# A change to a kernel

A Trainium2 kernel in raw Bass. Each change is traced through the code before it is run; then its result is given, and at the end why.

## The inputs

From the reference program:

~~~python
kernel_name = 'mk_metaformer_d2_conv_nhwc512_r4_b62b75'
~~~

The reference program's inputs, by name, type and shape:

~~~text
x: float32 [2, 16, 64, 128]
L0_conv_pos_bias: float32 [8, 64, 7]
L0_conv_W_qkv: float32 [128, 384]
L0_conv_W_out: float32 [128, 128]
L0_ffn_gate_w: float32 [8, 128]
L0_ffn_gate_b: float32 [8]
L0_ffn_sw1: float32 [2, 512, 128]
L0_ffn_sb1: float32 [2, 512]
L0_ffn_sw2: float32 [2, 128, 512]
L0_ffn_sb2: float32 [2, 128]
L0_ffn_rw1: float32 [8, 512, 128]
L0_ffn_rb1: float32 [8, 512]
L0_ffn_rw2: float32 [8, 128, 512]
L0_ffn_rb2: float32 [8, 128]
L1_conv_mask: float32 [1, 16, 1, 64, 64]
L1_conv_Wq: float32 [128, 128]
L1_conv_bq: float32 [128]
L1_conv_Wk: float32 [128, 128]
L1_conv_bk: float32 [128]
L1_conv_Wv: float32 [128, 128]
L1_conv_bv: float32 [128]
L1_conv_Wp: float32 [128, 128]
L1_conv_bp: float32 [128]
L1_conv_pos_bias: float32 [8, 64, 64]
L1_ffn_gate_w: float32 [8, 128]
L1_ffn_base_w1: float32 [8, 256, 128]
L1_ffn_spline_w1: float32 [8, 256, 128, 8]
L1_ffn_scaler_w1: float32 [8, 256, 128]
L1_ffn_base_w2: float32 [8, 256, 128]
L1_ffn_spline_w2: float32 [8, 256, 128, 8]
L1_ffn_scaler_w2: float32 [8, 256, 128]
L1_ffn_base_w3: float32 [8, 128, 256]
L1_ffn_spline_w3: float32 [8, 128, 256, 8]
L1_ffn_scaler_w3: float32 [8, 128, 256]
~~~

## The kernel

This version passes the check below. Parts that the changes do not touch are left out, as marked.

~~~python
from contextlib import ExitStack
import concourse.bass as bass
import numpy as np
from concourse import mybir
F32 = mybir.dt.float32
U32 = mybir.dt.uint32
F32R = mybir.dt.float32r
I32 = mybir.dt.int32
ACT = mybir.ActivationFunctionType
ALU = mybir.AluOpType
X = mybir.AxisListType.X
P = 128
TOKENS = 2048
TILES = TOKENS // P
GROUP = 4
TURNS = TILES // GROUP
HEADS = 8
DK = 16
PAIRS = HEADS // 2
BLK = 64
# ... lines 21 to 23 left out
EXPERTS = 8
SHARED = 2
FF0 = 512
CH0 = FF0 // P
ROW0 = 2 * FF0 + CH0
FF1 = 256
CH1 = FF1 // P
BASES = 8
# ... lines 32 to 37 left out
SCAL1 = SCAL12 + CH1 * P
CHOICES = 2
SLOT_TILES = CHOICES * TOKENS // P + EXPERTS - 1
SPARE = P
PAIRED = CHOICES * TILES
# ... lines 43 to 60 left out
    def __init__(self, sem, per_turn, credit=0):
        self.sem, self.per_turn, self.credit = sem, per_turn, credit
# ... lines 63 to 67 left out
    def __init__(self, sem, times=1, unroll=2, before=2):
        self.sem, self.times, self.unroll = sem, times, unroll
# ... lines 70 to 72 left out
    def wait(self, eng, turn, n, part=None):
# ... lines 74 to 76 left out
    def __init__(self, eng, sem, turn=0, per_turn=0, done=0):
        self.eng, self.sem, self.turn, self.per_turn, self.done = eng, sem, turn, per_turn, done
# ... lines 79 to 82 left out
def layer_norm_stats(sb, sem, tag, x_sb, eps, stats=None, arrivals=None):
    taken = stats is not None
    if not taken:
        stats = sb(f"{tag}_stats", [P, TILES, 6])
# ... lines 87 to 110 left out
def attention(nc, sem, tag, x_sb, consts, load, arrived, keys, bias_of, fill, w, eps, next_stats,
              x_stats=None, x_arrivals=None):
    V_BUFFERS = 8
# ... lines 114 to 116 left out
    with ExitStack() as own:
        def sb(name, shape, dt=F32):
            return own.enter_context(nc.sbuf_tensor(f"{tag}_{name}", shape, dt))
        def two(name, shape):
            return [sb(f"{name}{i}", shape) for i in range(2)]
        def ps(name, shape):
            return own.enter_context(nc.psum_tensor(f"{tag}_{name}", shape, F32))
        moments, rstd, stats_vector, stats_scalar = layer_norm_stats(sb, sem, "ln", x_sb, eps, x_stats, x_arrivals)
        xn = two("xn", [P, P])
# ... lines 126 to 168 left out
        added = sem("added")
        measured = sem("measured")
# ... lines 171 to 181 left out
        with nc.Block() as block:
# ... lines 183 to 186 left out
            def _(eng):
# ... lines 188 to 203 left out
                def score(n):
# ... lines 205 to 207 left out
                    for b in range(2):
                        for hp in range(PAIRS):
                            rows = slice(2 * DK * hp, 2 * DK * (hp + 1))
                            mm = eng.matmul(ps_S[:, hp, 0, b * BLK:(b + 1) * BLK],
# ... lines 212 to 215 left out
                def turn_probs(n):
                    after(eng, norm_p, n)
                    after(eng, probsT_ok, n - 1)
                    for hp in range(PAIRS):
                        mm = eng.transpose(ps_P[:, hp, :], weights[n % 2][:, 2 * hp:2 * hp + 2, :], ident)
                    mm.then_inc(probs_turned, 1)
                @stage
                def mix(n):
# ... lines 224 to 228 left out
                    for hp in range(PAIRS):
                        cols = slice(2 * DK * hp, 2 * DK * (hp + 1))
                        for b in range(2):
                            rows = slice(b * BLK, (b + 1) * BLK)
                            for r in range(2):
                                mm = eng.matmul(ps_Z[cols, b, 0, 0:BLK], v[n % V_BUFFERS][rows, r, cols],
# ... lines 235 to 249 left out
            def _(eng):
# ... lines 251 to 265 left out
                def scale_q(n):
                    after(eng, proj, n)
                    after(eng, scored, n - 2)
                    for r in range(2):
                        q = ps_qkv[:, 0, :].rearrange("p (b i) -> p b i", b=2)
                        if bq is not None:
                            ins = eng.activation(q_heads[n % 2][:, :, r, :], q, ACT.Identity, scale=q_scale[:, r:r + 1],
                                                 bias=q_bias[:, r:r + 1])
                        else:
                            ins = eng.activation(q_heads[n % 2][:, :, r, :], q, ACT.Copy, scale=q_scale[:, r:r + 1])
# ... lines 276 to 285 left out
                def copy_v(n):
# ... lines 287 to 290 left out
                    for r in range(2):
                        heads = "p (h r c) -> p h r c"
                        ins = eng.activation(v[n % V_BUFFERS][:, r, :].rearrange(heads, r=2, c=DK)[:, :, r, :],
# ... lines 294 to 314 left out
            def _(eng):
# ... lines 316 to 333 left out
                def add_bp(n):
                    after(eng, normed, n)
                    eng.sem_inc(gate, 1)
                    eng.tensor_tensor(x_sb[:, n, :], x_sb[:, n, :], bp, ALU.add).then_inc(based, 1)
# ... lines 338 to 343 left out
            def _(eng):
# ... lines 345 to 350 left out
                eng.tensor_scalar(q_scale[:, :], half, DK ** -0.5, None, ALU.mult).then_inc(ready, 1)
# ... lines 352 to 384 left out
                def add_out(n):
# ... lines 386 to 388 left out
                    eng.tensor_tensor(x_sb[:, n, :], x_sb[:, n, :], ps_out, ALU.add).then_inc(added, 1)
                @stage
                def measure(n):
                    after(eng, added, n)
                    eng.sem_inc(gate, 1)
                    eng.bn_stats(next_stats[:, n, :], x_sb[:, n, :]).then_inc(measured, 1)
                for i in range(TILES + LAST):
# ... lines 396 to 399 left out
                    measure(i - 7)
                    invert_sums(i - 4)
                    add_bias(i - 2)
                eng.wait_ge(measured, TILES)
def rank_experts(eng, chain, sb, scores, earlier, tag):
# ... lines 405 to 413 left out
    chain.after(eng.tensor_tensor(level[:, :, :, :], level[:, :, :, :], first, ALU.mult))
    chain.after(eng.tensor_tensor(above[:, :, :, :], above[:, :, :, :], level[:, :, :, :], ALU.add))
    chain.after(eng.tensor_reduce(rank[:, :, :], above[:, :, :, :], X, ALU.add))
# ... lines 417 to 468 stand in the diff
    best = sb(f"{tag}_best", [P, CHOICES, TILES])
    level = sb(f"{tag}_level", wide)
    first = sb(f"{tag}_first", [P, TILES])
    others = sb(f"{tag}_others", wide)
    order = smaller_first.unsqueeze(1).to_broadcast(wide)
    for k in range(CHOICES):
        if k == 1:
            chain.after(eng.scalar_tensor_tensor(others[:, :, :], choice[:, 0, :, :], far, scores, ALU.mult, ALU.add))
# ... lines 477 to 479 left out
        chain.after(eng.tensor_tensor(level[:, :, :], level[:, :, :], order, ALU.mult))
# ... lines 481 to 484 left out
def gelu_experts(nc, ctx, x_sb, consts, d, splines, wt, gate, b2, pos1, mask1, s_w, s_small, lane_hot, window_bias,
                 normed_dram, routed_dram, to_clear, stats):
    ident = consts[:, C_ID:C_ID + P]
    with ExitStack() as own:
        def sb(name, shape, dt=F32):
            return own.enter_context(nc.sbuf_tensor(f"f0_{name}", shape, dt))
        def ps(name, shape):
            return own.enter_context(nc.psum_tensor(f"f0_{name}", shape, F32))
        def sem(name):
            return ctx.enter_context(nc.semaphore(f"f0_{name}"))
        ALL = EXPERTS + SHARED
        X_BUFFERS = 6
# ... lines 497 to 499 left out
        moments, rstd, stats_vector, stats_scalar = layer_norm_stats(sb, sem, "ln", x_sb, 1e-5, stats)
        xn = sb("xn", [P, TILES, P])
        nT = sb("nT", [P, TILES, P])
# ... lines 503 to 509 stand in the diff
        goes_on = sb("goes_on", [P, EXPERTS, TILES])
        picked = sb("picked", [P, CHOICES, TILES, EXPERTS])
        base = sb("base", wide)
# ... lines 513 to 516 left out
        before = sb("before", [P, EXPERTS, EXPERTS])
# ... lines 518 to 521 left out
        slot = sb("slot", [P, CHOICES, TILES])
        slot_i = sb("slot_i", [P, CHOICES, TILES], I32)
        lane = sb("lane", [P, CHOICES, TILES])
        begins = sb("begins", [P, CHOICES, TILES])
        in_tile = sb("in_tile", [P, CHOICES, TILES, SLOT_TILES + 1])
        entry = sb("entry", [P, CHOICES, TILES, SLOT_TILES + 1], F32R)
        empty = sb("empty", [P, SLOT_TILES])
        rows = sb("rows", [P, CHOICES, TILES], U32)
        tokens = sb("tokens", [P, SLOT_TILES], U32)
        slot_x = [sb(f"slot_x{i}", [P, P]) for i in range(X_BUFFERS)]
        slot_xT = [sb(f"slot_xT{i}", [P, P]) for i in range(2)]
        wr = [sb(f"wr{i}", [P, ROW0]) for i in range(W_BUFFERS)]
        slot_h = [sb(f"slot_h{i}", [P, CH0, P]) for i in range(2)]
        slot_y = [sb(f"slot_y{i}", [P, P]) for i in range(Y_BUFFERS)]
        ps_up = [ps(f"ps_up{i}", [P, GROUP * P]) for i in range(3)]
        ps_dn = [ps(f"ps_dn{i}", [P, GROUP, P]) for i in range(3)]
        ps_t = ps("ps_t", [P, GROUP, P])
        ps_lists = ps("ps_lists", [P, GROUP * P])
        ps_g, ps_before, ps_total = (ps_lists[:, i * P:(i + 1) * P].rearrange("p (t e) -> p t e", e=EXPERTS)
                                     for i in range(3))
        ps_slots = ps_lists[:, 3 * P:3 * P + SLOT_TILES + 1]
        turning = [ps_t, ps_dn[0]]
        ps_xT = [ps_t[:, 0, :], ps_lists[:, 0:P]]
        ps_h = [p[:, :].rearrange("p (a b) -> p a b", a=CH0) for p in ps_up[0:2]]
        ps_y = [ps_dn[i][:, 0, :] for i in range(2)]
        STEPS = SHARED * TURNS
# ... lines 548 to 557 left out
        mixT_out = sem("mixT_out")
# ... lines 559 to 562 left out
        up = sem("up")
        acted = sem("acted")
        down = sem("down")
        added = sem("added")
        kept = sem("kept")
        in_x = [sem(f"in_x{i}") for i in range(X_BUFFERS)]
        in_w = [sem(f"in_w{i}") for i in range(W_BUFFERS)]
        out_y = [sem(f"out_y{i}") for i in range(Y_BUFFERS)]
        x_turned = sem("x_turned")
        x_copied = sem("x_copied")
        h_summed = sem("h_summed")
        h_ok = sem("h_ok")
        y_summed = sem("y_summed")
        y_ok = sem("y_ok")
        measured = sem("measured")
# ... lines 578 to 585 stand in the diff
                for s in to_clear:
                    eng.sem_clear(s)
                eng.wait_ge(normed, TILES)
                eng.dma_start(normed_dram[0:TOKENS, :].rearrange("(t p) c -> p t c", p=P), xn[:, :, :]).then_inc(kept, 16)
                eng.dma_start(normed_dram[TOKENS:, :], xn[:, 0, :]).then_inc(kept, 16)
                def lot(n):
                    return eng.value_load(lots[0:1, n:n + 1], min_val=SHARED, max_val=ALL - 1)
                def fetch(n):
# ... lines 594 to 597 left out
                    if n < W_BUFFERS:
                        eng.dma_start(wr[b][:, :], d["experts0"][bass.ds(now, 1), :, :]).then_inc(in_w[b], 16)
                        return
                    eng.wait_ge(y_summed, n - W_BUFFERS + 1)
                    with eng.If(now != lot(n - W_BUFFERS)):
                        eng.dma_start(wr[b][:, :], d["experts0"][bass.ds(now, 1), :, :]).then_inc(in_w[b], 16)
                    with eng.Else():
                        eng.sem_inc(in_w[b], 16)
                def store(n):
                    if n >= 0:
                        eng.wait_ge(y_ok, n + 1)
# ... lines 609 to 627 stand in the diff
                for g in range(TURNS + 1):
                    if g >= 1:
                        eng.wait_ge(turned_out, g)
                    if g < TURNS:
                        for t in range(GROUP):
                            eng.wait_ge(normed, g * GROUP + t + 1)
                            mm = eng.transpose(turning[g % 2][:, t, :], xn[:, g * GROUP + t, :], ident)
                        mm.then_inc(turned, 1)
                    if g >= 1:
                        for t in range((g - 1) * GROUP, g * GROUP):
                            mm = eng.matmul(ps_g[:, t, :], nT[:, t, :], gate[:, 0:EXPERTS], start=True, stop=True)
                mm.then_inc(gated, 1)
                def go_up(s):
                    a, g = divmod(s, TURNS)
                    eng.wait_ge(s_w[a], 16)
                    for c in range(CH0):
                        i = s * CH0 + c
                        if i >= 3:
                            eng.wait_ge(acted, i + 1 - 3)
                        eng.matmul(ps_up[i % 3][:, :], wt[a][:, c * P:(c + 1) * P],
                                   nT[:, g * GROUP:(g + 1) * GROUP, :], start=True, stop=True).then_inc(up, 1)
                def go_down(s):
                    a, g = divmod(s, TURNS)
                    eng.wait_ge(acted, (s + 1) * CH0)
                    if s >= 3:
                        eng.wait_ge(added, s - 2)
                    for t in range(GROUP):
                        for c in range(CH0):
                            mm = eng.matmul(ps_dn[s % 3][:, t, :], hid[s % 2][:, c, t * P:(t + 1) * P],
                                            wt[a][:, FF0 + c * P:FF0 + (c + 1) * P],
                                            start=(c == 0), stop=(c == CH0 - 1))
                    mm.then_inc(down, 1)
                def turn_mix(g):
                    eng.wait_ge(mixed, 1)
                    if g >= 1:
                        eng.wait_ge(mixT_out, g)
                    for t in range(GROUP):
                        mm = eng.transpose(ps_t[0:ALL, t, :], mix[:, g * GROUP + t, :], ident)
                    mm.then_inc(mixT_mm, 1)
                def output_biases(g):
                    s = STEPS + g
                    eng.wait_ge(mixT_out, g + 1)
                    eng.wait_ge(added, s - 2)
                    for t in range(GROUP):
                        mm = eng.matmul(ps_dn[s % 3][:, t, :], mixT[:, g * GROUP + t, :], b2[:, :],
                                        start=True, stop=True)
                    mm.then_inc(down, 1)
                def count():
                    eng.wait_ge(chosen_ok, 1)
                    eng.matmul(ps_before, consts[:, C_UPPER:C_UPPER + P], chosen[:, :, :], start=True, stop=True)
                    eng.matmul(ps_total, consts[:, C_ONES:C_ONES + P], chosen[:, :, :], start=True, stop=True)\
                       .then_inc(counted, 1)
                def list_slots():
                    for i in range(PAIRED):
                        k, t = divmod(i, TILES)
                        eng.wait_ge(hot, i + 1)
                        mm = eng.matmul(ps_slots, lane_hot[:, k, t, :], entry[:, k, t, :],
                                        start=(i == 0), stop=(i == PAIRED - 1))
                    mm.then_inc(listed, 1)
                for s in range(TURNS):
# ... lines 688 to 692 left out
                go_down(TURNS - 1)
                list_slots()
                def turn_x(n):
                    if n < SLOT_TILES:
                        eng.wait_ge(in_x[n % X_BUFFERS], 16 * (n // X_BUFFERS + 1))
                        if n >= 2:
                            eng.wait_ge(x_copied, n - 1)
                        eng.transpose(ps_xT[n % 2], slot_x[n % X_BUFFERS][:, :], ident).then_inc(x_turned, 1)
                def slot_up(n):
                    if n < SLOT_TILES:
# ... lines 703 to 707 left out
                        for c in range(CH0):
                            mm = eng.matmul(ps_h[n % 2][:, c, :], wr[b][:, c * P:(c + 1) * P], slot_xT[n % 2][:, :],
                                            start=True, stop=True)
                        mm.then_inc(h_summed, 1)
                def slot_down(n):
                    if n >= 0:
# ... lines 714 to 716 left out
                        for c in range(CH0):
                            mm = eng.matmul(ps_y[n % 2], slot_h[n % 2][:, c, :],
                                            wr[n % W_BUFFERS][:, FF0 + c * P:FF0 + (c + 1) * P],
                                            start=(c == 0), stop=(c == CH0 - 1))
                        mm.then_inc(y_summed, 1)
                eng.wait_ge(acted, TURNS * CH0)
                for n in range(2):
                    turn_x(n)
                eng.wait_ge(added, TURNS)
                for n in range(SLOT_TILES + 1):
                    slot_up(n)
                    turn_x(n + 2)
                    slot_down(n - 1)
                eng.wait_ge(h_ok, SLOT_TILES)
                for s in range(TURNS, STEPS + 1):
                    if s < STEPS:
                        go_up(s)
                    if s == TURNS:
                        eng.wait_ge(y_ok, SLOT_TILES)
                    else:
                        go_down(s - 1)
                        turn_mix(s - 1 - TURNS)
                for g in range(TURNS):
                    output_biases(g)
            @block.scalar
            def _(eng):
                stats_scalar(eng)
                for g in range(TURNS):
                    eng.wait_ge(turned, g + 1)
                    eng.activation(nT[:, g * GROUP:(g + 1) * GROUP, :], turning[g % 2][:, :, :], ACT.Copy)\
# ... lines 747 to 750 left out
                def gelus(s):
                    a = s // TURNS
                    if s >= 2:
                        eng.wait_ge(down, s - 1)
                    for c in range(CH0):
                        i = s * CH0 + c
# ... lines 757 to 759 left out
                def copy_mix(g):
                    eng.wait_ge(mixT_mm, g + 1)
                    eng.activation(mixT[:, g * GROUP:(g + 1) * GROUP, :], ps_t[0:ALL, :, :], ACT.Copy)\
                       .then_inc(mixT_out, 1)
                for s in range(TURNS):
                    gelus(s)
                def copy_x(n):
                    if n < SLOT_TILES:
                        eng.wait_ge(x_turned, n + 1)
# ... lines 769 to 771 left out
                def slot_gelu(n):
                    if n < SLOT_TILES:
                        b = n % W_BUFFERS
                        eng.wait_ge(h_summed, n + 1)
                        if n >= 2:
                            eng.wait_ge(y_summed, n - 1)
                        for c in range(CH0):
                            ins = eng.activation(slot_h[n % 2][:, c, :], ps_h[n % 2][:, c, :], ACT.Gelu,
                                                 bias=wr[b][:, 2 * FF0 + c:2 * FF0 + c + 1])
                        ins.then_inc(h_ok, 1)
                def copy_y(n):
                    if n >= 0:
                        b = n % Y_BUFFERS
                        eng.wait_ge(y_summed, n + 1)
# ... lines 786 to 788 left out
                for n in range(2):
                    copy_x(n)
                for n in range(SLOT_TILES + 1):
# ... lines 792 to 797 stand in the diff
                        copy_mix(s - 1 - TURNS)
                copy_mix(TURNS - 1)
            @block.gpsimd
            def _(eng):
                def gather(n):
                    if n < SLOT_TILES:
                        if n >= X_BUFFERS:
                            eng.wait_ge(x_turned, n - X_BUFFERS + 1)
                        eng.sem_inc(gate_sem, 1)
                        eng.indirect_dma_start(out=slot_x[n % X_BUFFERS][:, :], out_offset=None, in_=normed_dram,
                                               in_offset=bass.IndirectOffsetOnAxis(ap=tokens[:, n:n + 1], axis=0))\
                           .then_inc(in_x[n % X_BUFFERS], 16)
                def gather_back(m):
                    b = m % X_BUFFERS
                    t, k = divmod(m, CHOICES)
                    if m >= X_BUFFERS:
                        eng.wait_ge(measured, m - X_BUFFERS + 1)
                    eng.sem_inc(gate_sem, 1)
                    eng.indirect_dma_start(out=slot_x[b][:, :], out_offset=None, in_=routed_dram,
                                           in_offset=bass.IndirectOffsetOnAxis(ap=rows[:, k, t:t + 1], axis=0))\
                       .then_inc(in_x[b], 16)
                eng.wait_ge(kept, 32)
                eng.wait_ge(tokens_ok, 1)
                for n in range(SLOT_TILES):
                    gather(n)
                eng.wait_ge(tokens_ok, 2)
                eng.wait_ge(x_turned, SLOT_TILES)
                for b in range(Y_BUFFERS):
                    eng.wait_ge(out_y[b], 16 * len(range(b, SLOT_TILES, Y_BUFFERS)))
                for m in range(PAIRED):
                    gather_back(m)
            @block.vector
            def _(eng):
# ... lines 831 to 835 left out
                eng.tensor_scalar(smaller_first[:, :], starts[:, 0:EXPERTS], -1.0, float(EXPERTS * P), ALU.mult, ALU.add)
                stats_vector(eng)
                for t in range(TILES):
                    eng.tensor_scalar(xn[:, t, :], x_sb[:, t, :], moments[:, t, 0:1], rstd[:, t:t + 1],
                                      ALU.subtract, ALU.mult).then_inc(normed, 1)
                splines.prepare(eng, 0)
# ... lines 842 to 852 left out
                choice, weight = top_two(eng, chain, sb, probs[:, :, :], -4.0, smaller_first[:, :], "route")
                eng.tensor_tensor(chosen[:, :, :], choice[:, 0, :, :], choice[:, 1, :, :], ALU.add).then_inc(chosen_ok, 1)
                def add_shared(s):
                    eng.wait_ge(down, s + 1)
                    if s >= 1:
                        eng.wait_ge(added, s)
                    g = s % TURNS
                    at = slice(g * GROUP, (g + 1) * GROUP)
                    eng.tensor_tensor(x_sb[:, at, :], x_sb[:, at, :], ps_dn[s % 3][:, :, :], ALU.add)\
                       .then_inc(added, 1)
# ... lines 863 to 910 left out
                chain.after(eng.tensor_scalar(empty[:, :], found, 0.0, consts[:, C_SPARE:C_END], ALU.is_equal, ALU.mult))
                eng.scalar_tensor_tensor(tokens[:, :], found, -1.0, empty[:, :], ALU.add, ALU.add).then_inc(tokens_ok, 1)
                for s in range(1, TURNS):
                    add_shared(s)
                eng.tensor_copy(rows[:, :, :], slot[:, :, :]).then_inc(tokens_ok, 1)
                eng.tensor_tensor(mix[:, :, SHARED:], chosen[:, :, :], probs[:, :, :], ALU.mult).then_inc(mixed, 1)
                for e in range(1, 4):
                    splines.prepare(eng, e)
                shape = [P, PAIRS, 2, BLK]
                for n in range(WINDOWS // 2):
                    ins = eng.tensor_tensor(window_bias[:, n, :, :].rearrange("p (h b) k -> p h b k", b=2),
# ... lines 922 to 933 stand in the diff
                    xt = x_sb[:, t, :]
                    for k in range(CHOICES):
                        m = CHOICES * t + k
                        b = m % X_BUFFERS
                        eng.wait_ge(in_x[b], 16 * (arrivals[b] + m // X_BUFFERS + 1))
                        if k >= 1:
                            eng.wait_ge(measured, m)
                        eng.scalar_tensor_tensor(xt, slot_x[b][:, :], weight[:, k, t:t + 1], xt, ALU.mult, ALU.add)\
                           .then_inc(measured, 1)
                    eng.wait_ge(measured, CHOICES * (t + 1))
                    ins = eng.bn_stats(stats[:, t, :], x_sb[:, t, :])
                chain.after(ins)
def keep_busy(eng, ps_idle, consts, times):
    for _ in range(times):
        eng.matmul(ps_idle[:, :], consts[:, C_ID:C_ID + P], consts[:, 0:GROUP * P], start=True, stop=True)
def route(nc, ctx, x_sb, consts, d, normed_dram, out, slots, lots, stats):
    ident = consts[:, C_ID:C_ID + P]
    with ExitStack() as own:
        def sb(name, shape, dt=F32):
            return own.enter_context(nc.sbuf_tensor(f"rt_{name}", shape, dt))
        def ps(name, shape):
            return own.enter_context(nc.psum_tensor(f"rt_{name}", shape, F32))
        def sem(name):
            return ctx.enter_context(nc.semaphore(f"rt_{name}"))
        moments, rstd, stats_vector, stats_scalar = layer_norm_stats(sb, sem, "ln", x_sb, 1e-5, stats)
        wide = [P, TILES, EXPERTS]
        xn = sb("xn", [P, TILES, P])
# ... lines 961 to 964 left out
        choice = [sb(f"choice{k}", wide) for k in range(CHOICES)]
# ... lines 966 to 972 left out
        before = sb("before", [P, EXPERTS, EXPERTS])
# ... lines 974 to 1003 left out
        stored = sem("stored")
        s_chain = sem("chain")
        with nc.Block() as block:
            @block.sync
            def _(eng):
                eng.dma_start(gate[:, :], d["gate1"]).then_inc(s_gate, 16)
                eng.dma_start(out[0:TOKENS, :].rearrange("(t p) c -> p t c", p=P), x_sb[:, :, :]).then_inc(stored, 16)
                eng.dma_start(out[TOKENS:, :], x_sb[:, 0, :]).then_inc(stored, 16)
                eng.wait_ge(normed, TILES)
                eng.dma_start(normed_dram[0:TOKENS, :].rearrange("(t p) c -> p t c", p=P), xn[:, :, :])\
                   .then_inc(stored, 16)
                eng.dma_start(normed_dram[TOKENS:, :], xn[:, 0, :]).then_inc(stored, 16)
                eng.wait_ge(stored, 4 * 16)
            @block.tensor
            def _(eng):
                keep_busy(eng, ps_idle, consts, 2)
                eng.wait_ge(s_gate, 16)
                for g in range(TURNS + 1):
                    if g >= 1:
                        eng.wait_ge(turned_out, g)
                    if g < TURNS:
                        for t in range(GROUP):
                            eng.wait_ge(normed, g * GROUP + t + 1)
                            mm = eng.transpose(ps_t[:, t, :], xn[:, g * GROUP + t, :], ident)
                        mm.then_inc(turned, 1)
                    if g >= 1:
                        for t in range((g - 1) * GROUP, g * GROUP):
                            mm = eng.matmul(ps_g[:, t, :], nT[:, t, :], gate[:, :], start=True, stop=True)
                mm.then_inc(gated, 1)
# ... lines 1033 to 1039 left out
                for i in range(PAIRED):
                    k, t = divmod(i, TILES)
                    eng.wait_ge(hot, i + 1)
                    mm = eng.matmul(ps_slots[:, :, :], lane_hot[:, k, t, :], entry[:, k, t, :, :],
# ... lines 1044 to 1055 left out
            def _(eng):
# ... lines 1057 to 1135 left out
                weight = slots[:, :, 1].bitcast(F32)
# ... lines 1137 to 1149 left out
def spline_experts(nc, ctx, consts, ident, normed_dram, out, d, splines, slots, lots):
    with ExitStack() as own:
        def sb(name, shape, dt=F32):
            return own.enter_context(nc.sbuf_tensor(f"kan_{name}", shape, dt))
        def ps(name, shape):
            return own.enter_context(nc.psum_tensor(f"kan_{name}", shape, F32))
        def sem(name):
            return ctx.enter_context(nc.semaphore(f"kan_{name}"))
# ... lines 1158 to 1164 left out
        slot_x = [sb(f"slot_x{i}", [P, P]) for i in range(2)]
# ... lines 1166 to 1194 left out
        in_x, in_12, in_3 = pair("in_x"), pair("in_12", 2), pair("in_3", 2)
# ... lines 1196 to 1206 left out
        FIRST = 2
# ... lines 1208 to 1221 left out
        with nc.Block() as block:
            @block.sync
            def _(eng):
                base = d["experts1"].rearrange("e p r -> (e p) r")
                def fetch_weights(turn, n, prepared, buffer, table, base_buffer, base_table, arrived):
# ... lines 1227 to 1238 left out
                    with eng.Else():
                        eng.sem_inc(arrived.of(n), arrived.each)
                def fetch12(turn, n):
                    if exists(turn, n):
                        px.used.wait(eng, turn, n - 2)
                        eng.sem_inc(gate, 1)
                        at = BASES * 2 * FF1
                        fetch_weights(turn, n, lambda rows: rows, w12[n % 2][:, 0:at], splines.w12_dram,
                                      w12[n % 2][:, at:], lambda rows: rows[:, at:W12], in_12)
                def fetch3(turn, n):
                    if exists(turn, n):
                        ph.used.wait(eng, turn, n - 2)
                        eng.sem_inc(gate, 1)
                        w = w3[n % 2][:, :].rearrange("p (k c) -> p k c", k=CH1)
                        at = BASES * P
                        fetch_weights(turn, n, lambda rows: rows.rearrange("p (k c) -> p k c", k=CH1), w[:, :, 0:at],
                                      splines.w3_dram, w[:, :, at:],
                                      lambda rows: rows[:, W12:].rearrange("p (k c) -> p k c", k=CH1)[:, :, at:], in_3)
                splines.all_stored(eng)
                in_x.wait(eng, 0, 0)
                in_x.wait(eng, 0, 1)
                fetch12(0, 0)
                fetch12(0, 1)
                fetch3(0, 0)
                fetch3(0, 1)
# ... lines 1264 to 1269 left out
            def _(eng):
                for c in (px.turned, px.used, ph.used):
                    c.give_credit(eng)
                def turn_x(turn, n):
                    if exists(turn, n):
                        in_x.wait(eng, turn, n)
                        px.copied.wait(eng, turn, n - 2)
                        eng.transpose(ps_x[n % 2][:, :], slot_x[n % 2][:, :], ident).then_inc(px.turned.sem, 1)
                def layers12(turn, n):
                    if exists(turn, n):
# ... lines 1280 to 1283 left out
                        for m in range(2 * CH1):
                            for c in range(FEAT):
                                rhs = px.f[n % 2][:, c, :] if c < BASES else px.s[n % 2][:, :]
                                at = 2 * c * FF1 + m * P
                                mm = eng.matmul(ps_h[n % 2][:, m, :], w12[n % 2][:, at:at + P], rhs,
                                                start=(c == 0), stop=(c == BASES))
                        mm.then_inc(px.used.sem, 1)
                def layer3(turn, n):
                    if exists(turn, n):
# ... lines 1293 to 1296 left out
                        for i in range(CH1 * FEAT):
# ... lines 1298 to 1300 left out
                            mm = eng.matmul(ps_y[n % 2][:, :], lhs, w3[n % 2][:, i * P:(i + 1) * P],
                                            start=(i == 0), stop=(i == CH1 * FEAT - 1))
                        mm.then_inc(ph.used.sem, 1)
# ... lines 1304 to 1317 left out
            def _(eng):
# ... lines 1319 to 1323 left out
                def spread(part, turn, n):
                    part.copied.wait(eng, turn, n)
                    part.ready.wait(eng, turn, n - 2)
                    for j in range(FOLDS):
                        ins = eng.activation(part.t[n % 2][:, j, :], part.u[n % 2][:, :], ACT.Abs,
                                             bias=biases[:, j:j + 1], scale=KNOTS_PER_UNIT)
                    ins.then_inc(part.spread.sem, 1)
# ... lines 1331 to 1364 left out
                def store(turn, n):
                    if exists(turn, n):
                        ph.used.wait(eng, turn, n)
                        out_y.wait(eng, turn, n - 2)
                        slots_ok.wait(eng, turn, n)
                        eng.activation(y_sb[n % 2][:, :], ps_y[n % 2][:, :], ACT.Copy, scale=slots_y[n % 2][:, 1:2].bitcast(F32))\
                           .then_inc(y_ok.sem, 1)
# ... lines 1372 to 1393 left out
            def _(eng):
# ... lines 1395 to 1404 left out
                def bases(part, turn, n):
# ... lines 1406 to 1414 left out
                    for j in range(FOLDS):
                        ins = eng.scalar_tensor_tensor(part.f[n % 2][:, j, :], part.u[n % 2][:, :],
# ... lines 1417 to 1446 left out
            def _(eng):
                for c in (tokens_ok, slots_ok, out_y):
                    c.give_credit(eng)
                def gather_x(turn, n):
                    if exists(turn, n):
# ... lines 1452 to 1457 left out
                        eng.indirect_dma_start(out=slot_x[n % 2][:, :], out_offset=None, in_=normed_dram,
                                               in_offset=bass.IndirectOffsetOnAxis(ap=tokens_x[n % 2][:, 0:1], axis=0))\
                           .then_inc(in_x.of(n), 16)
# ... lines 1461 to 1464 left out
                def landed_y(turn, n):
                    if exists(turn, n):
                        scattered.wait(eng, turn, n)
                        eng.sem_inc(out_y.sem, 1)
                def scatter_y(turn, n):
                    if exists(turn, n):
                        y_ok.wait(eng, turn, n)
                        slots_ok.wait(eng, turn, n)
                        eng.sem_inc(gate, 1)
# ... lines 1474 to 1489 left out
def build(nc, d, out, stop=9):
    with ExitStack() as ctx:
        def sb(name, shape, dt=F32):
            return ctx.enter_context(nc.sbuf_tensor(name, shape, dt))
        def sem(name):
            return ctx.enter_context(nc.semaphore(name))
        x_sb = sb("x_sb", [P, TILES, P])
        consts = sb("consts", [P, C_END])
        ident = consts[:, C_ID:C_ID + P]
        stats = sb("stats", [P, TILES, 6])
        w0_sb = sb("w0_sb", [P, 4 * P])
        s_x = [sem(f"s_x{g}") for g in range(TURNS)]
# ... lines 1502 to 1511 left out
        routed_dram = nc.dram_tensor("routed_dram", (SLOT_TILES * P, P), F32).ap()
        with nc.sbuf_tensor("lane_hot", [P, CHOICES, TILES, P], F32R) as lane_hot:
# ... lines 1514 to 1518 left out
        splines = SplineWeights(lambda name, shape: prepared.enter_context(nc.sbuf_tensor(f"sw_{name}", shape, F32)),
                                lambda name: sem(f"sw_{name}"), d, w12_dram, w3_dram)
        with ExitStack() as early:
            def early_sb(name, shape):
                return early.enter_context(nc.sbuf_tensor(name, shape, F32))
            wt = [early_sb(f"wt{i}", [P, ROW0]) for i in range(SHARED)]
            gate0 = early_sb("gate0", [P, 2 * EXPERTS])
            b2 = early_sb("b2", [EXPERTS + SHARED, P])
# ... lines 1527 to 1530 left out
            with ExitStack() as own:
# ... lines 1532 to 1534 left out
                def load0(eng):
                    for g in range(TURNS):
                        at = slice(g * GROUP, (g + 1) * GROUP)
                        eng.dma_start(x_sb[:, at, :], d["x"].rearrange("(t p) c -> p t c", p=P)[:, at, :])\
# ... lines 1539 to 1542 left out
                    eng.dma_start(pads0[:, :, :], d["pads0"]).then_inc(s_w0, 16)
                    eng.dma_start(gate0[:, :], d["gate0"]).then_inc(s_small, 16)
                    eng.dma_start(b2[:, :], d["b2"]).then_inc(s_small, 16)
                    eng.dma_start(pos1[:, :, :], d["pos1"]).then_inc(s_small, 16)
# ... lines 1547 to 1553 stand in the diff
                    eng.wait_ge(s_w0, 48)
                def fill0(eng, logits):
                    for lg in logits:
                        eng.tensor_copy(lg[:, :, BLK:BLK + 2 * NEIGH], pads0[:, :, :]).then_inc(filled, 1)
                    eng.wait_ge(filled, len(logits))
                attention(nc, attention_sem, "a0", x_sb, consts, load0, arrived0, BLK + 2 * NEIGH,
                          lambda n: bias0[:, :, :], fill0,
                          {n: w0_sb[:, i * P:(i + 1) * P] for i, n in enumerate(("wq", "wk", "wv", "wo"))}, 1e-6, stats,
                          x_arrivals=s_x)
            gelu_experts(nc, ctx, x_sb, consts, d, splines, wt, gate0, b2, pos1, mask1, s_w, s_small, lane_hot, window_bias,
                         normed_dram, routed_dram, attention_sems.values(), stats)
        with ExitStack() as own:
            w1_sb = own.enter_context(nc.sbuf_tensor("w1_sb", [P, 4 * P + 2], F32))
            bp_row = own.enter_context(nc.sbuf_tensor("bp_row", [P, P], F32))
            bv_col = own.enter_context(nc.sbuf_tensor("bv_col", [P, 1], F32))
            s_w1 = sem("s_w1")
            def load1(eng):
                eng.dma_start(w1_sb[:, :], d["w1"]).then_inc(s_w1, 16)
                eng.dma_start(bp_row[:, :], d["rows1"][:, P:]).then_inc(s_w1, 16)
                eng.dma_start(bv_col[:, :], d["rows1"][0:1, 0:P].rearrange("o p -> p o")).then_inc(s_w1, 16)
            def arrived1(eng):
                eng.wait_ge(s_w1, 48)
            def fill1(eng, logits):
                pass
            w = {n: w1_sb[:, i * P:(i + 1) * P] for i, n in enumerate(("wq", "wk", "wv", "wo"))}
            w |= {"bq": w1_sb[:, 4 * P:4 * P + 1], "bk": w1_sb[:, 4 * P + 1:4 * P + 2],
                  "bv": bv_col[:, :], "bp": bp_row[:, :]}
            attention(nc, attention_sem, "a1", x_sb, consts, load1, arrived1, BLK,
                      lambda n: window_bias[:, n % (WINDOWS // 2), :, :],
                      fill1, w, 1e-6, stats, stats)
        prepared.close()
        route(nc, ctx, x_sb, consts, d, normed_dram, out, slots, lots, stats)
        spline_experts(nc, ctx, consts, ident, normed_dram, out, d, splines, slots, lots)
# ... lines 1587 to 1652 left out
~~~

## The check

Each version is built for the chip and then run in the instruction-level simulator with its race detector on. The run must end, and the outputs must be finite and agree with the reference within bounds. A version can fail by a data race, a semaphore race, a deadlock, NaN or inf, wrong values, a read of memory that it has not written, or a refusal by the build. The simulator fills memory that was never written with NaN and refuses most reads of bytes that still belong to an earlier tile.

## Change 1, to the kernel above

~~~diff
--- before.py
+++ after.py
@@ -417,52 +417,53 @@
     return rank
 class SplineWeights:
     FIRST = BASES * 2 * FF1
+    BUFFERS = 3
     def __init__(self, sb, sem, d, w12_dram, w3_dram):
         self.d, self.w12_dram, self.w3_dram = d, w12_dram, w3_dram
-        self.raw = [sb(f"raw{i}", [P, self.FIRST + CH1 * BASES * P]) for i in range(2)]
-        self.scal = [sb(f"scal{i}", [P, SCAL1]) for i in range(2)]
-        self.loaded = [sem(f"loaded{i}") for i in range(2)]
-        self.stored = [sem(f"stored{i}") for i in range(2)]
-        self.scaled = [sem(f"scaled{i}") for i in range(2)]
-        self.folded = [sem(f"folded{i}") for i in range(2)]
+        self.raw = [sb(f"raw{i}", [P, self.FIRST + CH1 * BASES * P]) for i in range(self.BUFFERS)]
+        self.scal = [sb(f"scal{i}", [P, SCAL1]) for i in range(self.BUFFERS)]
+        self.loaded = [sem(f"loaded{i}") for i in range(self.BUFFERS)]
+        self.stored = [sem(f"stored{i}") for i in range(self.BUFFERS)]
+        self.scaled = [sem(f"scaled{i}") for i in range(self.BUFFERS)]
+        self.folded = [sem(f"folded{i}") for i in range(self.BUFFERS)]
     def load(self, eng, e):
-        a = e % 2
-        if e >= 2:
-            eng.wait_ge(self.stored[a], 32 * (e // 2))
+        a = e % self.BUFFERS
+        if e >= self.BUFFERS:
+            eng.wait_ge(self.stored[a], 32 * (e // self.BUFFERS))
         eng.dma_start(self.raw[a][:, 0:self.FIRST], self.d["experts1"][e, :, 0:self.FIRST]).then_inc(self.loaded[a], 16)
         eng.dma_start(self.raw[a][:, self.FIRST:].rearrange("p (k c) -> p k c", k=CH1),
                       self.d["experts1"][e, :, W12:].rearrange("p (k c) -> p k c", k=CH1)[:, :, 0:BASES * P])\
            .then_inc(self.loaded[a], 16)
         eng.dma_start(self.scal[a][:, :], self.d["scalers1"][e, :, :]).then_inc(self.loaded[a], 16)
     def views(self, e):
-        raw, scal = self.raw[e % 2], self.scal[e % 2]
+        raw, scal = self.raw[e % self.BUFFERS], self.scal[e % self.BUFFERS]
         return (raw[:, 0:self.FIRST].rearrange("p (c o) -> p c o", c=BASES), scal[:, 0:SCAL12],
                 raw[:, self.FIRST:].rearrange("p (k c o) -> p k c o", k=CH1, c=BASES),
                 scal[:, SCAL12:].rearrange("p (k o) -> p k o", k=CH1))
     def prepare(self, eng, e):
-        a = e % 2
+        a = e % self.BUFFERS
         first, scal12, last, scal3 = self.views(e)
-        eng.wait_ge(self.loaded[a], 48 * (e // 2 + 1))
+        eng.wait_ge(self.loaded[a], 48 * (e // self.BUFFERS + 1))
         eng.tensor_tensor(first, first, scal12.unsqueeze(1).to_broadcast([P, BASES, 2 * FF1]), ALU.mult)\
            .then_inc(self.scaled[a], 1)
         eng.tensor_tensor(last, last, scal3.unsqueeze(2).to_broadcast([P, CH1, BASES, P]), ALU.mult)\
            .then_inc(self.scaled[a], 1)
-        eng.wait_ge(self.scaled[a], 2 * (e // 2) + 1)
+        eng.wait_ge(self.scaled[a], 2 * (e // self.BUFFERS) + 1)
         eng.tensor_tensor(first[:, 0:FOLDS, :], first[:, 0:FOLDS, :], first[:, FOLDS:, :], ALU.subtract)\
            .then_inc(self.folded[a], 1)
-        eng.wait_ge(self.scaled[a], 2 * (e // 2) + 2)
+        eng.wait_ge(self.scaled[a], 2 * (e // self.BUFFERS) + 2)
         for k in range(CH1):
             eng.tensor_tensor(last[:, k, 0:FOLDS, :], last[:, k, 0:FOLDS, :], last[:, k, FOLDS:, :],
                               ALU.subtract).then_inc(self.folded[a], 1)
     def store(self, eng, e):
-        a = e % 2
-        eng.wait_ge(self.folded[a], (1 + CH1) * (e // 2 + 1))
+        a = e % self.BUFFERS
+        eng.wait_ge(self.folded[a], (1 + CH1) * (e // self.BUFFERS + 1))
         rows = slice(e * P, (e + 1) * P)
         eng.dma_start(self.w12_dram[rows, :], self.raw[a][:, 0:self.FIRST]).then_inc(self.stored[a], 16)
         eng.dma_start(self.w3_dram[rows, :], self.raw[a][:, self.FIRST:]).then_inc(self.stored[a], 16)
     def all_stored(self, eng):
-        for a in range(2):
-            eng.wait_ge(self.stored[a], 32 * (EXPERTS // 2))
+        for a in range(self.BUFFERS):
+            eng.wait_ge(self.stored[a], 32 * len(range(a, EXPERTS, self.BUFFERS)))
 def top_two(eng, chain, sb, scores, far, smaller_first, tag):
     wide = [P, TILES, EXPERTS]
     choice = sb(f"{tag}_choice", [P, CHOICES, TILES, EXPERTS])
@@ -503,7 +504,7 @@
         probs = sb("probs", wide)
         top = sb("top", [P, TILES])
         mix = sb("mix", [P, TILES, ALL])
-        mixT = sb("mixT", [ALL, TILES, P])
+        mixT = xn[0:ALL, :, :]
         hid = [sb(f"hid{i}", [P, CH0, GROUP * P]) for i in range(2)]
         chosen = sb("chosen", wide)
         smaller_first = sb("smaller_first", [P, EXPERTS])
@@ -578,8 +579,8 @@
         s_chain = sem("chain")
         gate_sem = sem("gate")
         arrivals = [len(range(b, SLOT_TILES, X_BUFFERS)) for b in range(X_BUFFERS)]
-        STORE = {4: 1, 9: 2, 18: 3, 24: 4, 34: 5}
-        LOAD = {9: 3, 14: 4, 23: 5, 29: 6, 38: 7}
+        STORE = {5: 1, 10: 2, 15: 3, 20: 4, 25: 5, 33: 6}
+        LOAD = {10: 4, 15: 5, 20: 6, 25: 7}
         with nc.Block() as block:
             @block.sync
             def _(eng):
@@ -609,19 +610,14 @@
                         eng.dma_start(routed_dram[n * P:(n + 1) * P, :], slot_y[n % Y_BUFFERS][:, :])\
                            .then_inc(out_y[n % Y_BUFFERS], 16)
                 splines.store(eng, 0)
-                splines.load(eng, 2)
+                splines.load(eng, 3)
                 eng.wait_ge(lots_ok, 1)
                 for n in range(W_BUFFERS):
                     fetch(n)
                 for n in range(SLOT_TILES):
                     fetch(n + W_BUFFERS)
                     store(n)
-                    if n in LOAD:
-                        splines.load(eng, LOAD[n])
-                    if n in STORE:
-                        splines.store(eng, STORE[n])
-                for e in (6, 7):
-                    splines.store(eng, e)
+                splines.store(eng, EXPERTS - 1)
             @block.tensor
             def _(eng):
                 eng.wait_ge(s_small, 64)
@@ -792,6 +788,10 @@
                     slot_gelu(n)
                     copy_x(n + 2)
                     copy_y(n - 1)
+                    if n in STORE:
+                        splines.store(eng, STORE[n])
+                    if n in LOAD:
+                        splines.load(eng, LOAD[n])
                 for s in range(TURNS, STEPS):
                     gelus(s)
                     if s >= TURNS + 1:
@@ -922,12 +922,9 @@
                                             pos1[:, :, :].unsqueeze(2).to_broadcast(shape),
                                             mask1[:, 2 * n:2 * n + 2, :].unsqueeze(1).to_broadcast(shape), ALU.add)
                 chain.after(ins)
-                for e in range(4, 7):
+                for e in range(4, EXPERTS):
                     splines.prepare(eng, e)
-                for s in range(TURNS, TURNS + 2):
-                    add_shared(s)
-                splines.prepare(eng, 7)
-                for s in range(TURNS + 2, STEPS + TURNS):
+                for s in range(TURNS, STEPS + TURNS):
                     add_shared(s)
                 eng.wait_ge(added, STEPS + TURNS)
                 for t in range(TILES):
@@ -1547,7 +1544,7 @@
                     eng.dma_start(mask1[:, :, :], d["mask1"]).then_inc(s_small, 16)
                     for i in range(SHARED):
                         eng.dma_start(wt[i][:, :], d["experts0"][i, :, :]).then_inc(s_w[i], 16)
-                    for e in range(2):
+                    for e in range(SplineWeights.BUFFERS):
                         splines.load(eng, e)
                 def arrived0(eng):
                     eng.wait_ge(s_c, 16)
~~~

### Trace

1. Hunks in order.
 - `SplineWeights`: two buffers become `BUFFERS = 3`. This touches `raw`, `scal`, `loaded`, `stored`, `scaled`, `folded`, and every index and threshold.
 - `mixT` becomes `xn[0:ALL, :, :]`.
 - `STORE` and `LOAD` get new tables.
 - Sync: the first reload is expert 3 rather than 2. The tables leave the sync loop, and the tail stores only expert 7.
 - Scalar: the slot loop now runs the tables, store before load.
 - Vector: `prepare(4..7)` runs without a break, then every `add_shared`.
 - `load0`: three initial loads.

2. Buffer map: a=0 holds experts 0, 3, 6; a=1 holds 1, 4, 7; a=2 holds 2, 5. Loads 0, 1, 2 come from `load0`, load 3 from sync, loads 4 to 7 from scalar at n = 10, 15, 20, 25. Stores: 0 on sync; 1, 2, 3, 4, 5, 6 on scalar at n = 5, 10, 15, 20, 25, 33; 7 on sync. Each expert is loaded and stored once.

3. Are reloads early? `load` waits `stored[a] >= 32 * (e // 3)`.
 - e=3: `stored[0]` >= 32, both DMAs of store 0.
 - e=4 at n=10: `stored[1]` >= 32, from store 1 at n=5.
 - e=5 at n=15: `stored[2]` >= 32, from store 2 at n=10.
 - e=6 at n=20: `stored[0]` >= 64, stores 0 and 3.
 - e=7 at n=25: `stored[1]` >= 64, stores 1 and 4.
 
 Each needed store is issued earlier in program order or on sync. The Trainium skill's DMA page says that only the full increment means that the data landed. Each threshold is the total issued by then on that semaphore, so a later DMA cannot fill the count in place of an earlier one. Store 7, which also adds to `stored[1]`, waits on `folded[1]`, which needs load 7.

4. Thresholds in `prepare`: e=7 waits `loaded[1]` >= 144, three loads of 48; `scaled[1]` >= 5, then 6; `folded[1]` reaches 9, and store 7 waits 3 * 3 = 9. For e=5: 96, 3, 4, and `folded[2]` >= 6. These agree. `all_stored` uses `len(range(a, 8, 3))` = 3, 3, 2, so 96, 96, 64, which are the true totals.

5. Can increments from two queues race? `loaded[0]` for e=6 comes from scalar, after `stored[0]` >= 64. That follows `folded[0]` >= 6, which follows the vector wait of 96 in `prepare(3)`. So the earlier wait is met before the later increments begin. `stored[0]` takes 32 from sync, then 32 from scalar; store 3 follows load 3, which waited on the first 32. The increments are chained.

6. Does moving waits to scalar close a cycle? At n=5 scalar waits `folded[1]` >= 3 from `prepare(1)`, which vector reaches after `add_shared(3)`. That needs `down` >= 4, from `go_down(TURNS - 1)`, which tensor issues before the slot loop; its `acted` comes from `gelus(0..3)`, issued by scalar before the slot loop. `prepare(3)` needs load 3, which sync issues right after store 0, and store 0 needs only `prepare(0)`, placed before routing. No wait closes back on n=5.

7. Middle trips: vector `prepare(4)` waits for load 4 at n=10. Scalar reaches n=10 after the work of slots 0 to 10, which uses tensor, scalar, sync fetches and gpsimd gathers. Besides the stores' own waits on `folded`, that loop waits for vector on `added >= TURNS`, `lots_ok >= 1` and `tokens_ok >= 1`, these three all before `prepare(1)`. Store 4 at n=20 needs `prepare(4)`, fed at n=10; store 5 at n=25 is fed at n=15; store 6 at n=33 at n=20. Load 7 at n=25 feeds `prepare(7)`. Sync's store 7 follows all row stores. Every feed precedes its need.

8. Vector now runs `prepare(7)` before `add_shared(4)`. Tensor's `go_down(7)` waits `added` >= 5 and so stalls until then; `prepare(7)` needs only load 7 from n=25, inside the slot loop that tensor has already finished. The stall ends. `ps_dn[1]` and `ps_dn[0]` keep their guards, since `add_shared(s)` still waits `down >= s + 1`.

9. `mixT` on `xn`: is `xn` still being read when `copy_mix(0)` writes partitions 0 to 9? Readers printed are the early transposes on tensor and two DMAs incrementing `kept`. The transposes precede the `mixT_mm` increment on the same in-order engine, and `copy_mix` waits `mixT_mm`. For the DMAs: gpsimd does `eng.wait_ge(kept, 32)` before any `gather`; gathers raise `in_x`; tensor's `turn_x` waits `in_x`; `turn_mix` comes after the slot loop. The chain kept, gather, `in_x`, `mixT_mm`, `copy_mix` is complete, with 32 being both DMAs in full.

10. Is the aliased operand legal? Stationary `mixT[:, t, :]` is 10 partitions by 128, F32, starting at partition 0, as is `b2`. The output of `activation` and its input `ps_t[0:ALL, ...]` both have 10 partitions. Each `copy_mix(g)` trip writes before `output_biases(g)` passes its wait `mixT_out` >= g+1. The slice is a view with the same three dimensions. It closes.

11. Legality on scalar: plain F32 DMAs without cast may be issued from ACT, by the Trainium skill's DMA page. They touch SBUF and DRAM only, and their `wait_ge` on `folded` orders them after vector. No scalar activation touches `raw`.

12. Space: one more buffer costs 6144 * 4 = 24576 bytes of `raw` plus the `SCAL1` row; `mixT` gives back 16 * 128 * 4 = 8192. The growth is not small, but `SCAL12`, `W_BUFFERS`, `WINDOWS` and many tensors stand in lines left out, so no total can be formed. Four added semaphores likewise meet an unseen count.

13. After the kernel's first part, `prepared.close()` frees `raw` before `route`, while stores 5, 6 and 7 are awaited by the printed lines only in `all_stored`. In the version before, stores 6 and 7 stood in the same position with buffers 0 and 1. Whether `route` writes those bytes, and what ends a block, is not printed. Store 6 is now issued from scalar and buffer 2 adds store 5; the printed lines show neither a reuse of their bytes nor a wait that closes it. This remains an open risk, not a finding.

14. Weighing: the counts, table order, waits across queues and alias all close. The riskiest new access is the scalar write into `xn`, closed by `eng.wait_ge(kept, 32)` through the gathers. Left open are space, first met at the build, and then the late stores against `route`. Neither is shown to fail, so the forecast is a pass with moderate confidence.

Verdict before the run: it passes the check (chance of passing: 73 in 100).

### Result

The version failed with a data race.

~~~text
RaceCondition: Single-core race (core 0)
WRITE(rt_gate) without proper synchronization with prior op READ(sw_raw0) that updates sw_stored0 to 96, but this WRITE only waited on sw_stored0 >= 64. Both are SDMA packets (numbered per (queue, engine) ring, over the whole run, in the order their producers registered them): prior is packets on HWDGE queue of Activation (qActDynamicHW) engines 0,1,2,3,4,5,6,7,8,9,10,11,12,13,14,15 (#23 on engine 0); current is packets on HWDGE queue of SP (qSPDynamicHW) engines 0,1,2,3,4,5,6,7,8,9,10,11,12,13,14,15 (#94 on engine 0): different DMA queues, and nothing but a waited semaphore orders packets acr [cut]
Prior Instruction I-4332 : ACT DMACopy out=[dt.float32@w3_dram_set+1572864:[[2048, 128], [1, 2048]]] in=[dt.float32@sw_raw0_set+4096:[[6144, 128], [1, 2048]]] queue=qActDynamicHW mode=Copy oob_is_err=True cce_op=AluOpType.bypass single_packet=False ant_dge_precooked=True  update:S[sw_stored0]+=16
Current Instruction I-6786 :  SP DMACopy out=[dt.float32@rt_gate_set:[[8, 128], [1, 8]]] in=[dt.float32@in_gate1_set:[[8, 128], [1, 8]]] queue=qSPDynamicHW mode=Copy oob_is_err=True cce_op=AluOpType.bypass single_packet=False ant_dge_precooked=True  update:S[rt_s_gate]+=16
~~~

## Trying a fix

Step 13 left this open: store 6's `w3_dram` DMA on the Activation queue takes `sw_stored0` to 96, but SP's `rt_gate` write is ordered only after 64. Store 5's `stored[2]` lacks a wait likewise. Waiting for all three totals before the expert block ends covers both.

~~~diff
--- before.py
+++ after.py
@@ -619,4 +619,5 @@
                     store(n)
                 splines.store(eng, EXPERTS - 1)
+                splines.all_stored(eng)
             @block.tensor
             def _(eng):
~~~

Sync now waits for 96, 96 and 64 before it can reach the `rt_gate` DMA. Stores 5 and 6 come from the scalar slot loop and need nothing after sync's tail, so no cycle appears. No buffer or semaphore is added. Other engines' reuse of the bytes relies on a likely barrier at the block's end. A second fault hidden later in `route` or the spline part is possible but seems less likely. Chance of passing: 88 in 100.

The patched version passed the check.

The run confirms that the wait for 96, 96 and 64 clears the race and brings no deadlock; the patched version was not run on a chip. The patch cures the fault and keeps the whole change. It also waits for store 7, and gives up any overlap of the last stores with sync's loads for attention `a1`. The barrier at the block's end is a guess, but sync's own order needs none. Cover for store 5 was not tested alone.

## Why change 1 failed

The deciding rule is in the message: across DMA queues only a waited semaphore orders packets. The Trainium skill's DMA page agrees. Before the change store 6 sat on sync, the queue of the gate load, and within one ring a later packet's write comes after an earlier packet's read, which likely satisfied the checker. On a chip nothing orders the pair in the failing version either, so corrupted `w3_dram` rows are possible; with an attention layer between them, whether a run would suffer is unclear.

The trace in hindsight. Step 13 reached the place and let it go: "This remains an open risk, not a finding." It leaned on "In the version before, stores 6 and 7 stood in the same position", and although it also noted "Store 6 is now issued from scalar", it did not draw the consequence: the change took store 6 off the queue that it had shared with the gate load.

The printed lines were enough for suspicion to become the forecast. `prepared.close()` stands before `route(...)`, whose first sync instruction writes a fresh SBUF tensor with no wait, and `all_stored` came only in `spline_experts`. Exact overlap of `rt_gate` with `raw0` was not printed, but reuse of freed space was the likely case. The patched version puts that wait at the end of sync's part in `gelu_experts`.

Steps 3 to 5 are right on thresholds, yet they check only reuse by `load`, not reuse by later tensors after the free. Step 5 also miscounts where it says that `stored[0]` takes "32 from sync, then 32 from scalar": stores 3 and 6 are both on scalar, which makes 64 from there, and the 32 left out are those of store 6, which the message names. Step 14 is false where it says that "waits across queues" all close: store 6 on scalar against the gate load on sync does not. It also named the scalar write into `xn` the riskiest new access, and put unseen space ahead of the late stores. The counts in steps 4, 8 and 12 hold on recount.

To carry over. When a change moves a DMA that reads a buffer to the other HWDGE queue (SP or Activation), find who next writes those bytes after the buffer is freed, and require a waited completion semaphore before that write, because order that came from sharing one queue is gone. The exception is a write by a DMA that, for every byte the two share, comes later in the same ring (same queue and same engine) as the moved read: there the ring itself puts the write after the read.
